# A change to a kernel

A Trainium2 kernel in raw Bass. Each change is traced through the code before it is run; then its result is given, and at the end why.

## The inputs

From the reference program:

~~~python
kernel_name = 'mk_sandwich_d1_jaxref_r8_9dc564'
~~~

The reference program's inputs, by name, type and shape:

~~~text
L0_attn_x: float32 [8, 256, 128]
L0_attn_W_qkv: float32 [128, 384]
L0_attn_b_qkv: float32 [384]
L0_attn_W_out: float32 [128, 128]
L0_attn_b_out: float32 [128]
L0_attn_rel_bias: float32 [257, 16]
L0_ffn_w1_w: float32 [512, 128]
L0_ffn_w1_s: float32 [512]
L0_ffn_w2_w: float32 [512, 128]
L0_ffn_w2_s: float32 [512]
L0_ffn_h1_w: float32 [512, 512]
L0_ffn_h1_s: float32 [512]
L0_ffn_h2_w: float32 [512, 512]
L0_ffn_h2_s: float32 [512]
L0_ffn_w3_w: float32 [128, 512]
L0_ffn_w3_s: float32 [128]
~~~

## The kernel

This version passes the check below. Parts that the changes do not touch are left out, as marked.

~~~python
import concourse.bass as bass
from concourse import mybir
from contextlib import ExitStack
F32 = mybir.dt.float32
F32R = mybir.dt.float32r
I32 = mybir.dt.int32
AX = mybir.AxisListType
ALU = mybir.AluOpType
ACT = mybir.ActivationFunctionType
B, S, D = 8, 256, 128
H, DK = 16, 8
HID = 512
P = 128
EPS = 1e-5
TOK = B * S
NT = TOK // P
TPB = S // P
MAX_REL = 128
REL = 2 * MAX_REL + 1
WIN = P + S
EXT = WIN + P - 1
CH = 512
NCH = TOK // CH
TPC = CH // P
BPC = CH // S
NK = HID // P
PAIRS = H // 2
GROUPS = H // 4
HALF = H // 2
PARTS = 4
KROWS = PARTS * DK
VC = DK + 1
PRING = 4
RANGES = 2
RPAIRS = PAIRS // RANGES
W1, W2, W_H1, W_H2, W3 = 0, HID, 2 * HID, 2 * HID + NK * HID, 2 * HID + 2 * NK * HID
WCOLS = W3 + NK * D
WPIECE = 512
GSLOTS = 3
UNITS = ((0, 2), (2, 2), (4, 4), (8, 4), (12, 4))
NU = len(UNITS)
UNIT_OF = (0, 1, 2, 2, 3, 3, 4, 4)
SLOT_HEAD = [s + HALF * k for s in range(PAIRS) for k in range(2)]
BY_PE = (7,)
BY_DVE = (2, 5)
LOW_AT_SLOT = {2 * s + k: 2 * i + k for i, s in enumerate(BY_PE) for k in range(2)}
def windows(ap, start, step, count, width):
    return bass.AP(tensor=ap.tensor, offset=ap.offset + start, ap=[list(ap.ap[0]), [step, count], [1, width]])
# ... lines 49 to 57 left out
def build(nc, x, wq, wk, wv, bqk, bv, wo, bo, ext, w1, s1, w2, s2, h1, h1s, h2, h2s, w3, w3s,
          ident_in, out):
    ctx = ExitStack()
    with ctx:
        def sb(name, shape, dt=F32):
            return ctx.enter_context(nc.sbuf_tensor(name, shape, dt))
        def sem(name):
            return ctx.enter_context(nc.semaphore(name))
        ident = sb("ident", [P, P])
# ... lines 67 to 74 left out
        xs = sb("xs", [P, NT, D])
# ... lines 76 to 78 left out
        mhalf = sb("mhalf", [P, TPC])
        table_loaded = sb("table_loaded", [P, 1])
        xn = sb("xn", [P, TPC, D])
        xT = sb("xT", [P, CH])
# ... lines 83 to 93 left out
        raw = sb("raw", [P, H, WIN])
        hi_at, lo_at = 0, H * WIN
        rows_at = lo_at + 2 * len(BY_PE) * WIN
        room = sb("room", [P, max(rows_at + 4 * PAIRS * S, 2 * NK * CH * (GSLOTS + 1))], F32R)
        table_hi = room[:, hi_at:lo_at].rearrange("p (h c) -> p h c", h=H)
        table_lo = room[:, lo_at:rows_at].rearrange("p (h c) -> p h c", h=2 * len(BY_PE))
        q_rows = room[:, rows_at:rows_at + 2 * PAIRS * S].rearrange("p (a h n) -> p a h n", a=2, h=PAIRS)
        k_rows = room[:, rows_at + 2 * PAIRS * S:rows_at + 4 * PAIRS * S].rearrange(
            "p (a h n) -> p a h n", a=2, h=PAIRS)
        g_parts = room[:, 0:2 * NK * CH * GSLOTS].rearrange("p (a q k n) -> p a q k n", a=2, q=GSLOTS, k=NK)
        a1_parts = room[:, 2 * NK * CH * GSLOTS:2 * NK * CH * (GSLOTS + 1)].rearrange(
            "p (a k n) -> p a k n", a=2, k=NK)
        vx = sb("vx", [P, NT, H, VC])
        mx = sb("mx", [P, RANGES, TPB, 2, RPAIRS])
        mrow = sb("mrow", [2 * RPAIRS, RANGES, S], F32R)
# ... lines 109 to 124 left out
        hs = sb("hs", [P, 4, NK])
        w3s_sb = sb("w3s_sb", [P, 1])
        act_f = ring[:, 0:2 * NK * CH].rearrange("p (a k n) -> p a k n", a=2, k=NK)
        gate = raw[:, :, :].rearrange("p h c -> p (h c)")[:, 0:2 * CH].rearrange("p (a n) -> p a n", a=2)
        y3T = y_and_z[:, 0:CH]
        x_norm = (xn[:, 0:2, :], xn[:, 2:4, :], y_and_z[:, :].rearrange("p (t d) -> p t d", t=TPC), xn, xn)
        place = [ctx.enter_context(nc.psum_tensor(f"place{i}", [P, 2, 2 * S], F32)) for i in range(3)]
        pv = ctx.enter_context(nc.psum_tensor("pv", [P, 512], F32))
        misc = ctx.enter_context(nc.psum_tensor("misc", [P, 512], F32))
        bank = [place[0][:, 0, :], place[0][:, 1, :], place[1][:, 0, :], place[1][:, 1, :],
                place[2][:, 0, :], place[2][:, 1, :], pv[:, :], misc[:, :]]
        TBANK, QBANK, KBANK, VBANK = (0, 4, 0, 7, 7), (1, 6, 1, 7, 7), (2, 7, 0, 7, 7), (3, 5, 6, 7, 7)
        GBANK = ((0, 1), (2, 3))
        HBANK = ((4, 5, 6, 4), (5, 6, 4, 5))
        def max_tile(i):
            return place[1 + i % 2 if i < PAIRS else i % 3]
        def score_tile(i):
            return place[i % 3]
        SHARED = PAIRS - 2
        q_first = nc.dram_tensor("q_first", (PARTS, P, S), F32, kind="Internal").ap()
        k_first = nc.dram_tensor("k_first", (PARTS, P, S), F32, kind="Internal").ap()
        q_dram = nc.dram_tensor("q_parts", (2, P, TOK), F32, kind="Internal").ap()
        k_dram = nc.dram_tensor("k_parts", (3, P, TOK), F32, kind="Internal").ap()
# ... lines 148 to 167 left out
        rstd_set = sem("rstd_set")
# ... lines 169 to 211 left out
        up_ready = sem("up_ready")
        silu_done = sem("silu_done")
        gate_set = sem("gate_set")
        g_hi_act = sem("g_hi_act")
        g_lo_pool = sem("g_lo_pool")
        g_hi_dve = sem("g_hi_dve")
        g_lo_dve = sem("g_lo_dve")
        a1_ready = sem("a1_ready")
        a1_set = sem("a1_set")
        a1_hi_set = sem("a1_hi_set")
        a1_lo_set = sem("a1_lo_set")
        a2_ready = sem("a2_ready")
        a2_set = sem("a2_set")
        a2_hi_set = sem("a2_hi_set")
        a2_lo_set = sem("a2_lo_set")
        y3_ready = sem("y3_ready")
        y3T_set = sem("y3T_set")
        y3_back = sem("y3_back")
        y3_set = sem("y3_set")
        y3_norm = sem("y3_norm")
        out_set = sem("out_set")
        out_done = sem("out_done")
        block = ctx.enter_context(nc.Block())
        def layer_parts(c, i, k):
            if i == 0:
                return a1_parts[:, 0, k, :], a1_parts[:, 1, k, :]
            return g_parts[:, 0, c % GSLOTS, k, :], g_parts[:, 1, c % GSLOTS, k, :]
        ZERO_DMAS = 2
        MROW_DMAS = 2
        PARTS_OUT = 4 * 16
        FIRST_DMAS = 4
        SECOND_DMAS = 8
        ROW_DMAS = 8
        POST_MOMENTS = 2 * NU
        TABLE_BY_ACT = 6
        scale = float(1.0 / DK ** 0.5)
        def matrix_of(piece):
            return sum(piece * WPIECE >= at for at in (W2, W_H1, W_H2, W3))
        WPIECES = WCOLS // WPIECE
        HIGH_AT = ((0, 1, 2), (3, 4), (5, 6), (7, 8), (9, 10), (), (), ())
        LOW_AT = ((), (0,), (1,), (2, 3), (7, 4), (8, 5), (9, 6), (10,))
        POOL_PIECES = 7
        GPLACE = (0, 1, 1, 0)
        def biases_by(pairs, b, s):
            return b * len(pairs) + sum(i <= s for i in pairs)
        BY_ACT = tuple(s for s in range(PAIRS) if s not in BY_PE + BY_DVE)
        def wait_max_place(eng, i):
            if 2 <= i < PAIRS:
                eng.wait_ge(ms_read, i - 1)
            elif i == PAIRS:
                eng.wait_ge(ms_read, PAIRS)
            elif i > PAIRS:
                eng.wait_ge(exp_done, i - PAIRS)
        def wait_score_place(eng, i):
            if i == 0:
                eng.wait_ge(qk_lo_set, 6)
            elif i == 1:
                eng.wait_ge(ms_read, PAIRS - 1)
# ... lines 270 to 290 left out
        def _(sp):
# ... lines 292 to 389 left out
                    sp.wait_ge(st_ready, b * PAIRS + PAIRS)
                    load_rows(b + 2, 1)
            ov = out.rearrange("(t p) d -> p t d", p=P)
            for c in range(NCH):
                sp.wait_ge(out_set, c + 1)
                sp.dma_start(ov[:, c * TPC:(c + 1) * TPC, :], xs[:, c * TPC:(c + 1) * TPC, :]).then_inc(out_done, 16)
            sp.wait_ge(out_done, NCH * 16)
        @block.gpsimd
        def _(pool):
            nc.gpsimd.memset(mhalf[:, :], -0.5).then_inc(const_set, 1)
            nc.gpsimd.memset(zeros[:, :].bitcast(F32), 0.0).then_inc(ones_set, 1)
            nc.gpsimd.memset(ones[:, :].bitcast(F32), 1.0).then_inc(ones_set, 1)
            nc.gpsimd.memset(vx[:, :, :, DK:VC], 1.0).then_inc(const_set, 1)
            pool.wait_ge(const_set, 2)
            def inv_std(n, width, at=0):
                pool.wait_ge(var_set, n)
                nc.gpsimd.tensor_tensor(rstd[:, at:at + width], mv[:, at:at + width, 1], mhalf[:, 0:width],
                                        ALU.pow).then_inc(rstd_set, 1)
            def x_inv_std(u):
                inv_std(u + 1, UNITS[u][1], UNITS[u][0])
            def table_high(s):
                pool.wait_ge(raw_in[s], 16)
                nc.gpsimd.tensor_copy(table_hi[:, 2 * s:2 * s + 2, :],
                                      raw[:, 2 * s:2 * s + 2, :]).then_inc(table_hi_pool, 1)
            x_inv_std(0)
            x_inv_std(1)
            x_inv_std(2)
            x_inv_std(3)
            for s in range(TABLE_BY_ACT, PAIRS):
                table_high(s)
            for i, s in enumerate(BY_PE):
                pool.wait_ge(table_hi_pool, s - TABLE_BY_ACT + 1)
                nc.gpsimd.tensor_tensor(table_lo[:, 2 * i:2 * i + 2, :], raw[:, 2 * s:2 * s + 2, :],
                                        table_hi[:, 2 * s:2 * s + 2, :].bitcast(F32),
                                        ALU.subtract).then_inc(table_lo_set, 1)
            x_inv_std(4)
            for b in range(B - 2):
                inv_std(b * 2 + NU + 1, TPB)
                inv_std(b * 2 + NU + 2, TPB)
            def weights_low(piece):
                cols = slice(piece * WPIECE, (piece + 1) * WPIECE)
                pool.wait_ge(w_hi_set, piece + 1)
                nc.gpsimd.tensor_tensor(w_lo[:, cols], w_lo[:, cols], w_hi[:, cols].bitcast(F32),
                                        ALU.subtract).then_inc(w_lo_set, 1)
            def gate_low(c):
                for k in range(0, NK, 2):
                    pool.wait_ge(g_hi_act, c * (NK // 2) + k // 2 + 1)
                    hi, lo = layer_parts(c, 1, k)
                    nc.gpsimd.tensor_tensor(lo, act_f[:, GPLACE[c], k, :], hi.bitcast(F32),
                                            ALU.subtract).then_inc(g_lo_pool, 1)
            for piece in range(POOL_PIECES):
                weights_low(piece)
            inv_std((B - 2) * 2 + NU + 1, TPB)
            inv_std((B - 2) * 2 + NU + 2, TPB)
            gate_low(0)
            gate_low(1)
            gate_low(2)
            inv_std((B - 1) * 2 + NU + 1, TPB)
            inv_std((B - 1) * 2 + NU + 2, TPB)
            gate_low(3)
            for c in range(NCH):
                inv_std(c + NU + 2 * B + 1, TPC)
        @block.vector
        def _(dve):
            nc.vector.memset(blank[:, :].bitcast(F32), 0.0).then_inc(blank_set, 1)
            def moments(src, tiles, base, at=0):
                for t in range(tiles):
                    last = nc.vector.bn_stats(stats[:, t, :], src(t))
                last.then_inc(dve_order, 1)
                dve.wait_ge(dve_order, base + 1)
                for t in range(tiles):
                    last = nc.vector.bn_aggr(mv[:, at + t, :], stats[:, t, :])
                last.then_inc(dve_order, 1)
                dve.wait_ge(dve_order, base + 2)
                var = mv[:, at:at + tiles, 1]
                nc.vector.tensor_scalar(var, var, EPS, None, ALU.add).then_inc(var_set, 1)
            def normalize(dst, src, t, at=0):
                return nc.vector.tensor_scalar(dst, src, mv[:, at + t, 0:1], rstd[:, at + t:at + t + 1],
                                               ALU.subtract, ALU.mult)
# ... lines 469 to 532 left out
            def weigh(b, it):
                dve.wait_ge(o_ready, b * TPB + it + 1)
                heads = misc[:, :].rearrange("p (h c) -> p h c", h=H)
                n = b * 6 + base + 1 + it
                nc.vector.reciprocal(rsum[:, :], heads[:, :, DK]).then_inc(dve_order, 1)
                dve.wait_ge(dve_order, n)
                nc.vector.tensor_tensor(
                    on[:, it, :].rearrange("p (h d) -> p h d", h=H), heads[:, :, 0:DK],
                    rsum[:, :].rearrange("p (h o) -> p h o", o=1).broadcast_to((P, H, DK)),
                    ALU.mult).then_inc(on_set, 1)
# ... lines 543 to 561 left out
            def second_norm(b):
                dve.wait_ge(rstd_set, b * 2 + NU + 2)
                if b > 0:
                    dve.wait_ge(zT_ready, b)
                for t in range(TPB):
                    last = normalize(z[:, t, :], xs[:, b * TPB + t, :], t)
                last.then_inc(z_set, 1)
            def z_low(b):
                dve.wait_ge(z_hi_set, b + 1)
                tok = slice(b * S, (b + 1) * S)
                nc.vector.tensor_tensor(z_parts[:, 1, tok], misc[:, 0:S], z_parts[:, 0, tok].bitcast(F32),
                                        ALU.subtract).then_inc(z_lo_set, 1)
# ... lines 574 to 621 left out
            dve.wait_ge(w_low_max_set, WPIECES)
            nc.vector.tensor_reduce(w_low_top[:, :], w_low_max[:, :], AX.X, ALU.max).then_inc(w_low_top_set, 1)
            dve.wait_ge(w_low_row, 1)
            nc.vector.tensor_reduce(w_low_any[:, :], bank[0][0:1, 0:P], AX.X, ALU.max).then_inc(w_low_any_set, 1)
            base3 = base + 6 * B
            def layer_low(c, i, tiles=range(NK)):
                for k in tiles:
                    dve.wait_ge((a1_hi_set, a2_hi_set)[i], c * NK + (k + 1))
                    hi, lo = layer_parts(c, i, k)
                    nc.vector.tensor_tensor(lo, act_f[:, i, k, :], hi.bitcast(F32),
                                            ALU.subtract).then_inc((a1_lo_set, a2_lo_set)[i], 1)
            dve.wait_ge(scales_in, 80)
            def gates(c):
                def split(k):
                    n = c * (NK // 2) + k // 2 + 1
                    hi, lo = layer_parts(c, 1, k)
                    tile = act_f[:, GPLACE[c], k, :]
                    dve.wait_ge(gate_set, c * NK + k + 1)
                    nc.vector.tensor_copy(hi, tile).then_inc(g_hi_dve, 1)
                    dve.wait_ge(g_hi_dve, n)
                    nc.vector.tensor_tensor(lo, tile, hi.bitcast(F32), ALU.subtract).then_inc(g_lo_dve, 1)
                for k in range(NK):
                    dve.wait_ge(silu_done, c * NK + (k + 1))
                    if c == 2:
                        dve.wait_ge((g_lo_pool, g_lo_dve)[k % 2], NK // 2 + k // 2 + 1)
                    if c == 3:
                        dve.wait_ge(a1_lo_set, NK + k + 1)
                    nc.vector.scalar_tensor_tensor(
                        out=act_f[:, GPLACE[c], k, :], in0=bank[GBANK[k % 2][1]], scalar=hs[:, 1, k:k + 1],
                        in1=gate[:, k % 2, :], op0=ALU.mult, op1=ALU.mult).then_inc(gate_set, 1)
                    if k == 2:
                        split(1)
                split(3)
            gates(0)
            weigh(B - 1, 0)
            gates(1)
            weigh(B - 1, 1)
            layer_low(0, 0)
            gates(2)
            attn_moments(B - 1)
            layer_low(0, 1, (0, 1))
            residual(B - 1)
            layer_low(0, 1, (2, 3))
            second_norm(B - 1)
            layer_low(1, 0)
            z_low(B - 1)
            layer_low(1, 1)
            gates(3)
            def last_norm(c):
                dve.wait_ge(y3_set, c + 1)
                moments(lambda t: xn[:, t, :], TPC, c * 2 + base3)
                dve.wait_ge(rstd_set, c + (NU + 2 * B + 1))
                for t in range(TPC):
                    last = normalize(xn[:, t, :], xn[:, t, :], t)
                last.then_inc(y3_norm, 1)
                dve.wait_ge(y3_norm, c + 1)
                xc = xs[:, c * TPC:(c + 1) * TPC, :]
                nc.vector.tensor_tensor(xc, xc, xn[:, :, :], ALU.add).then_inc(out_set, 1)
            last_norm(0)
            for c in range(2, NCH):
                layer_low(c, 0)
                layer_low(c, 1)
                last_norm(c - 1)
            last_norm(NCH - 1)
        @block.scalar
        def _(act):
            for dst, src in ((wq_sb, wq), (wk_sb, wk), (bq_sb, bqk)):
# ... lines 689 to 693 left out
            def keep_xT(u):
                act.wait_ge(xnT_ready, u + 1)
                if u == 4:
                    act.wait_ge(v_ready, 4)
                nc.scalar.copy(xT_of[u], bank[TBANK[u]][:, 0:UNITS[u][1] * P]).then_inc(xT_set, 1)
            def q_and_k_high(u, i):
                act.wait_ge((q_ready, k_ready)[i], u + 1)
# ... lines 701 to 742 left out
            def keep_weighted(b, g):
                act.wait_ge(pv_ready, b * GROUPS + (g + 1))
                nc.scalar.copy(oT[:, b % 2, g, :], reverse(pv[:, 0:S])).then_inc(oT_set, 1)
            def keep_onT(b):
                act.wait_ge(onT_ready, b + 1)
                nc.scalar.copy(onT[:, :], misc[:, 0:S]).then_inc(onT_set, 1)
            def keep_zT(b):
                act.wait_ge(zT_ready, b + 1)
                nc.scalar.copy(z_parts[:, 0, b * S:(b + 1) * S], misc[:, 0:S]).then_inc(z_hi_set, 1)
            def weights_high(piece):
                act.wait_ge(ffn_w_in[matrix_of(piece)], 16)
                cols = slice(piece * WPIECE, (piece + 1) * WPIECE)
                nc.scalar.copy(w_hi[:, cols], w_lo[:, cols]).then_inc(w_hi_set, 1)
# ... lines 756 to 795 left out
                            weights_high(piece)
            keep_zT(B - 2)
            keep_weighted(B - 1, GROUPS - 1)
            act.wait_ge(scales_in, 80)
            def gates(c):
                def high(k):
                    act.wait_ge(gate_set, c * NK + (k + 1))
                    nc.scalar.copy(layer_parts(c, 1, k)[0], act_f[:, GPLACE[c], k, :]).then_inc(g_hi_act, 1)
                for k in range(NK):
                    act.wait_ge(up_ready, c * NK + (k + 1))
                    if c * NK + k >= 2:
                        act.wait_ge(gate_set, c * NK + (k - 1))
                    nc.scalar.activation(gate[:, k % 2, :], bank[GBANK[k % 2][0]], ACT.Silu,
                                         scale=hs[:, 0, k:k + 1]).then_inc(silu_done, 1)
                    if k % 2 == 1:
                        high(k - 1)
            def gates_split(n):
                act.wait_ge(g_lo_pool, n * NK // 2)
                act.wait_ge(g_lo_dve, n * NK // 2)
            def layer(c, i, first=False):
                ready, done, hi_set, lo_set = ((a1_ready, a1_set, a1_hi_set, a1_lo_set),
                                               (a2_ready, a2_set, a2_hi_set, a2_lo_set))[i]
                for k in range(NK):
                    act.wait_ge(ready, c * NK + (k + 1))
                    if not first:
                        act.wait_ge(lo_set, c * NK + (k - NK + 1))
                    nc.scalar.activation(act_f[:, i, k, :], bank[HBANK[i][k]], ACT.Gelu,
                                         scale=hs[:, 2 + i, k:k + 1]).then_inc(done, 1)
                    act.wait_ge(done, c * NK + (k + 1))
                    nc.scalar.copy(layer_parts(c, i, k)[0], act_f[:, i, k, :]).then_inc(hi_set, 1)
            def keep_y3T(c):
                act.wait_ge(y3_ready, c + 1)
                nc.scalar.mul(y3T[:, :], bank[7], w3s_sb[:, 0:1]).then_inc(y3T_set, 1)
            def keep_y3(c, first=False):
                act.wait_ge(y3_back, c + 1)
                if not first:
                    act.wait_ge(out_set, c)
                nc.scalar.copy(xn[:, :, :].rearrange("p t d -> p (t d)"), bank[7]).then_inc(y3_set, 1)
            gates(0)
            gates(1)
            gates_split(1)
            layer(0, 0, first=True)
            keep_onT(B - 1)
            gates(2)
            gates_split(3)
            layer(0, 1, first=True)
            layer(1, 0)
            keep_zT(B - 1)
            layer(1, 1)
            keep_y3T(0)
            gates(3)
            keep_y3(0, first=True)
            gates_split(NCH)
            for c in range(2, NCH):
                layer(c, 0)
                keep_y3T(c - 1)
                layer(c, 1)
                keep_y3(c - 1)
            keep_y3T(NCH - 1)
            keep_y3(NCH - 1)
        @block.tensor
        def _(pe):
            mm = nc.tensor.matmul
            def stream(o, weights, columns, count):
                for _ in range(count):
                    mm(o[:, 0:2 * P], weights[:, :], windows(columns[:, :], 0, 0, 2, P), start=True, stop=True,
                       skip_group_check=True)
# ... lines 863 to 973 left out
            def back(b, it):
                if it == 0:
                    pe.wait_ge(oT_set, b * GROUPS + GROUPS)
                else:
                    pe.wait_ge(on_set, b * TPB + it)
                for g in range(GROUPS):
                    last = nc.tensor.transpose(misc[:, g * P:(g + 1) * P], oT[:, b % 2, g, it * P:(it + 1) * P],
                                               ident[:, :])
                last.then_inc(o_ready, 1)
            def heads_T(b):
                pe.wait_ge(on_set, b * TPB + TPB)
                for it in range(TPB):
                    last = nc.tensor.transpose(misc[:, it * P:(it + 1) * P], on[:, it, :], ident[:, :])
                last.then_inc(onT_ready, 1)
            def project(b):
                pe.wait_ge(onT_set, b + 1)
                for it in range(TPB):
                    last = mm(misc[:, it * P:(it + 1) * P], onT[:, it * P:(it + 1) * P], wo_sb[:, :],
                              start=True, stop=True)
                last.then_inc(y_ready, 1)
            def norm_T(b):
                pe.wait_ge(z_set, b + 1)
                for it in range(TPB):
                    last = nc.tensor.transpose(misc[:, it * P:(it + 1) * P], z[:, it, :], ident[:, :])
                last.then_inc(zT_ready, 1)
# ... lines 999 to 1086 left out
            pe.wait_ge(exp_done, B * PAIRS)
            mm(bank[0][0:1, 0:P], w_low_top[:, :], ident[:, :], start=True, stop=True).then_inc(w_low_row, 1)
            def product(o, weight, x, exact, first=True, last=True):
                hi, lo = x
                w = w_hi[:, weight]
                mm(o, w, hi, start=first, stop=False)
                done = mm(o, w, lo, start=False, stop=last and exact)
                if not exact:
                    mm(o, w_lo[:, weight], hi.bitcast(F32), start=False, stop=False)
                    done = mm(o, w_lo[:, weight], lo.bitcast(F32), start=False, stop=last)
                return done
            def columns(at, j, k, width):
                return slice(at + j * width + k * P, at + j * width + (k + 1) * P)
            def gates(c, exact):
                zc = [z_parts[:, a, c * CH:(c + 1) * CH] for a in range(2)]
                for k in range(NK):
                    if c * NK + k >= 2:
                        pe.wait_ge(gate_set, c * NK + k - 1)
                    product(bank[GBANK[k % 2][0]], columns(W1, 0, k, HID), zc, exact)
                    product(bank[GBANK[k % 2][1]], columns(W2, 0, k, HID), zc, exact).then_inc(up_ready, 1)
            def layer1(c, exact, first=False):
                pe.wait_ge(g_hi_act, c * (NK // 2) + NK // 2)
                pe.wait_ge(g_lo_pool, c * (NK // 2) + NK // 2)
                pe.wait_ge(g_lo_dve, c * (NK // 2) + NK // 2)
                for k in range(NK):
                    if k < 2 and not first:
                        pe.wait_ge(a2_set, c * NK + (k - 1))
                    if k == 3:
                        pe.wait_ge(a1_set, c * NK + 1)
                    for j in range(NK):
                        last = product(bank[HBANK[0][k]], columns(W_H1, j, k, HID), layer_parts(c, 1, j), exact,
                                       first=(j == 0), last=(j == NK - 1))
                    last.then_inc(a1_ready, 1)
            def layer2(c, exact):
                for k in range(NK):
                    if k < 3:
                        pe.wait_ge(a1_set, c * NK + (k + 2))
                    else:
                        pe.wait_ge(a2_set, c * NK + 1)
                    for j in range(NK):
                        if k == 0:
                            pe.wait_ge(a1_lo_set, c * NK + (j + 1))
                        last = product(bank[HBANK[1][k]], columns(W_H2, j, k, HID), layer_parts(c, 0, j), exact,
                                       first=(j == 0), last=(j == NK - 1))
                    last.then_inc(a2_ready, 1)
            def layer3(c, exact, first=False):
                if not first:
                    pe.wait_ge(y3_set, c)
                for j in range(NK):
                    pe.wait_ge(a2_lo_set, c * NK + (j + 1))
                    last = product(bank[7], columns(W3, j, 0, D), layer_parts(c, 1, j), exact,
                                       first=(j == 0), last=(j == NK - 1))
                last.then_inc(y3_ready, 1)
            def tokens_back(c):
                pe.wait_ge(y3T_set, c + 1)
                for t in range(TPC):
                    last = nc.tensor.transpose(bank[7][:, t * P:(t + 1) * P], y3T[:, t * P:(t + 1) * P], ident[:, :])
                last.then_inc(y3_back, 1)
            def ffn(exact):
                gates(0, exact)
                pe.wait_ge(z_lo_set, B - 1)
                back(B - 1, 0)
                gates(1, exact)
                back(B - 1, 1)
                layer1(0, exact, first=True)
                heads_T(B - 1)
                gates(2, exact)
                project(B - 1)
                layer2(0, exact)
                layer1(1, exact)
                pe.wait_ge(y_read, B)
                norm_T(B - 1)
                layer2(1, exact)
                pe.wait_ge(z_hi_set, B)
                pe.wait_ge(z_lo_set, B)
                layer3(0, exact, first=True)
                gates(3, exact)
                tokens_back(0)
                for c in range(2, NCH):
                    layer1(c, exact)
                    layer3(c - 1, exact)
                    layer2(c, exact)
                    tokens_back(c - 1)
                layer3(NCH - 1, exact)
                tokens_back(NCH - 1)
            pe.wait_ge(w_hi_set, WPIECES)
            pe.wait_ge(w_lo_set, POOL_PIECES)
            pe.wait_ge(w_lo_dve, WPIECES - POOL_PIECES)
# ... lines 1175 to 1181 left out
def kernel(**inputs):
# ... lines 1183 to 1193 left out
    tiles = lambda v: v.reshape(NK, P).T
# ... lines 1195 to 1209 left out
    args = [nc.dram_tensor(k, v.shape, mybir.dt.from_np(v.dtype), kind="ExternalInput").ap() for k, v in arrays.items()]
    out = nc.dram_tensor("out", (TOK, D), F32, kind="ExternalOutput").ap()
# ... lines 1212 to 1215 left out
~~~

## The check

Each version is built for the chip and then run in the instruction-level simulator with its race detector on. The run must end, and the outputs must be finite and agree with the reference within bounds. A version can fail by a data race, a semaphore race, a deadlock, NaN or inf, wrong values, a read of memory that it has not written, or a refusal by the build. The simulator fills memory that was never written with NaN and refuses most reads of bytes that still belong to an earlier tile.

## Change 1, to the kernel above

~~~diff
--- before.py
+++ after.py
@@ -36,7 +36,9 @@
 W1, W2, W_H1, W_H2, W3 = 0, HID, 2 * HID, 2 * HID + NK * HID, 2 * HID + 2 * NK * HID
 WCOLS = W3 + NK * D
 WPIECE = 512
-GSLOTS = 3
+SLOTS = 4
+G_SLOT, A1_SLOT, A2_SLOT = (0, 1, 3, 0), (3, 2, 2, 1), (0, 1, 3, 2)
+G_HALF, A1_HALF, A2_HALF = (0, 1, 1, 1), (0, 1, 0, 1), (0, 0, 0, 1)
 UNITS = ((0, 2), (2, 2), (4, 4), (8, 4), (12, 4))
 NU = len(UNITS)
 UNIT_OF = (0, 1, 2, 2, 3, 3, 4, 4)
@@ -94,15 +96,13 @@
         raw = sb("raw", [P, H, WIN])
         hi_at, lo_at = 0, H * WIN
         rows_at = lo_at + 2 * len(BY_PE) * WIN
-        room = sb("room", [P, max(rows_at + 4 * PAIRS * S, 2 * NK * CH * (GSLOTS + 1))], F32R)
+        room = sb("room", [P, max(rows_at + 4 * PAIRS * S, 2 * NK * CH * SLOTS)], F32R)
         table_hi = room[:, hi_at:lo_at].rearrange("p (h c) -> p h c", h=H)
         table_lo = room[:, lo_at:rows_at].rearrange("p (h c) -> p h c", h=2 * len(BY_PE))
         q_rows = room[:, rows_at:rows_at + 2 * PAIRS * S].rearrange("p (a h n) -> p a h n", a=2, h=PAIRS)
         k_rows = room[:, rows_at + 2 * PAIRS * S:rows_at + 4 * PAIRS * S].rearrange(
             "p (a h n) -> p a h n", a=2, h=PAIRS)
-        g_parts = room[:, 0:2 * NK * CH * GSLOTS].rearrange("p (a q k n) -> p a q k n", a=2, q=GSLOTS, k=NK)
-        a1_parts = room[:, 2 * NK * CH * GSLOTS:2 * NK * CH * (GSLOTS + 1)].rearrange(
-            "p (a k n) -> p a k n", a=2, k=NK)
+        ffn_parts = room[:, 0:2 * NK * CH * SLOTS].rearrange("p (q a k n) -> p q a k n", a=2, q=SLOTS, k=NK)
         vx = sb("vx", [P, NT, H, VC])
         mx = sb("mx", [P, RANGES, TPB, 2, RPAIRS])
         mrow = sb("mrow", [2 * RPAIRS, RANGES, S], F32R)
@@ -135,7 +135,9 @@
                 place[2][:, 0, :], place[2][:, 1, :], pv[:, :], misc[:, :]]
         TBANK, QBANK, KBANK, VBANK = (0, 4, 0, 7, 7), (1, 6, 1, 7, 7), (2, 7, 0, 7, 7), (3, 5, 6, 7, 7)
         GBANK = ((0, 1), (2, 3))
-        HBANK = ((4, 5, 6, 4), (5, 6, 4, 5))
+        A1_BANK = ((4, 5, 6, 0), (1, 2, 3, 4), (4, 5, 6, 4), (5, 6, 0, 1))
+        A2_BANK = ((5, 6, 4, 5), (6, 4, 5, 6), (2, 3, 4, 5), (6, 0, 1, 2))
+        Y3_BANK, BACK_BANK = (3, 4), (5, 6)
         def max_tile(i):
             return place[1 + i % 2 if i < PAIRS else i % 3]
         def score_tile(i):
@@ -214,7 +216,6 @@
         gate_set = sem("gate_set")
         g_hi_act = sem("g_hi_act")
         g_lo_pool = sem("g_lo_pool")
-        g_hi_dve = sem("g_hi_dve")
         g_lo_dve = sem("g_lo_dve")
         a1_ready = sem("a1_ready")
         a1_set = sem("a1_set")
@@ -227,15 +228,17 @@
         y3_ready = sem("y3_ready")
         y3T_set = sem("y3T_set")
         y3_back = sem("y3_back")
+        last_y3_ready = [sem(f"last_y3_ready{h}") for h in range(2)]
+        last_y3T_set = [sem(f"last_y3T_set{h}") for h in range(2)]
+        last_back = [sem(f"last_back{h}") for h in range(2)]
         y3_set = sem("y3_set")
         y3_norm = sem("y3_norm")
         out_set = sem("out_set")
         out_done = sem("out_done")
         block = ctx.enter_context(nc.Block())
-        def layer_parts(c, i, k):
-            if i == 0:
-                return a1_parts[:, 0, k, :], a1_parts[:, 1, k, :]
-            return g_parts[:, 0, c % GSLOTS, k, :], g_parts[:, 1, c % GSLOTS, k, :]
+        def parts_of(slot, k):
+            return ffn_parts[:, slot, 0, k, :], ffn_parts[:, slot, 1, k, :]
+        LAST = NCH - 1
         ZERO_DMAS = 2
         MROW_DMAS = 2
         PARTS_OUT = 4 * 16
@@ -251,7 +254,8 @@
         HIGH_AT = ((0, 1, 2), (3, 4), (5, 6), (7, 8), (9, 10), (), (), ())
         LOW_AT = ((), (0,), (1,), (2, 3), (7, 4), (8, 5), (9, 6), (10,))
         POOL_PIECES = 7
-        GPLACE = (0, 1, 1, 0)
+        def wait_gate_low(eng, c, k):
+            eng.wait_ge((g_lo_pool, g_lo_dve)[k % 2], c * (NK // 2) + k // 2 + 1)
         def biases_by(pairs, b, s):
             return b * len(pairs) + sum(i <= s for i in pairs)
         BY_ACT = tuple(s for s in range(PAIRS) if s not in BY_PE + BY_DVE)
@@ -390,10 +394,11 @@
                     sp.wait_ge(st_ready, b * PAIRS + PAIRS)
                     load_rows(b + 2, 1)
             ov = out.rearrange("(t p) d -> p t d", p=P)
-            for c in range(NCH):
+            for c in range(NCH + 1):
+                first, tiles = (c * TPC, TPC) if c < LAST else (LAST * TPC + (c - LAST) * TPB, TPB)
                 sp.wait_ge(out_set, c + 1)
-                sp.dma_start(ov[:, c * TPC:(c + 1) * TPC, :], xs[:, c * TPC:(c + 1) * TPC, :]).then_inc(out_done, 16)
-            sp.wait_ge(out_done, NCH * 16)
+                sp.dma_start(ov[:, first:first + tiles, :], xs[:, first:first + tiles, :]).then_inc(out_done, 16)
+            sp.wait_ge(out_done, (NCH + 1) * 16)
         @block.gpsimd
         def _(pool):
             nc.gpsimd.memset(mhalf[:, :], -0.5).then_inc(const_set, 1)
@@ -433,9 +438,9 @@
                                         ALU.subtract).then_inc(w_lo_set, 1)
             def gate_low(c):
                 for k in range(0, NK, 2):
-                    pool.wait_ge(g_hi_act, c * (NK // 2) + k // 2 + 1)
-                    hi, lo = layer_parts(c, 1, k)
-                    nc.gpsimd.tensor_tensor(lo, act_f[:, GPLACE[c], k, :], hi.bitcast(F32),
+                    pool.wait_ge(g_hi_act, c * NK + k + 1)
+                    hi, lo = parts_of(G_SLOT[c], k)
+                    nc.gpsimd.tensor_tensor(lo, act_f[:, G_HALF[c], k, :], hi.bitcast(F32),
                                             ALU.subtract).then_inc(g_lo_pool, 1)
             for piece in range(POOL_PIECES):
                 weights_low(piece)
@@ -443,12 +448,14 @@
             inv_std((B - 2) * 2 + NU + 2, TPB)
             gate_low(0)
             gate_low(1)
-            gate_low(2)
             inv_std((B - 1) * 2 + NU + 1, TPB)
             inv_std((B - 1) * 2 + NU + 2, TPB)
+            gate_low(2)
             gate_low(3)
-            for c in range(NCH):
+            for c in range(LAST):
                 inv_std(c + NU + 2 * B + 1, TPC)
+            for half in range(2):
+                inv_std(LAST + half + NU + 2 * B + 1, TPB, half * TPB)
         @block.vector
         def _(dve):
             nc.vector.memset(blank[:, :].bitcast(F32), 0.0).then_inc(blank_set, 1)
@@ -625,46 +632,44 @@
             nc.vector.tensor_reduce(w_low_any[:, :], bank[0][0:1, 0:P], AX.X, ALU.max).then_inc(w_low_any_set, 1)
             base3 = base + 6 * B
             def layer_low(c, i, tiles=range(NK)):
+                slot, half = ((A1_SLOT, A1_HALF), (A2_SLOT, A2_HALF))[i]
                 for k in tiles:
                     dve.wait_ge((a1_hi_set, a2_hi_set)[i], c * NK + (k + 1))
-                    hi, lo = layer_parts(c, i, k)
-                    nc.vector.tensor_tensor(lo, act_f[:, i, k, :], hi.bitcast(F32),
+                    hi, lo = parts_of(slot[c], k)
+                    nc.vector.tensor_tensor(lo, act_f[:, half[c], k, :], hi.bitcast(F32),
                                             ALU.subtract).then_inc((a1_lo_set, a2_lo_set)[i], 1)
             dve.wait_ge(scales_in, 80)
             def gates(c):
-                def split(k):
-                    n = c * (NK // 2) + k // 2 + 1
-                    hi, lo = layer_parts(c, 1, k)
-                    tile = act_f[:, GPLACE[c], k, :]
-                    dve.wait_ge(gate_set, c * NK + k + 1)
-                    nc.vector.tensor_copy(hi, tile).then_inc(g_hi_dve, 1)
-                    dve.wait_ge(g_hi_dve, n)
-                    nc.vector.tensor_tensor(lo, tile, hi.bitcast(F32), ALU.subtract).then_inc(g_lo_dve, 1)
+                def low(k):
+                    dve.wait_ge(g_hi_act, c * NK + k + 1)
+                    hi, lo = parts_of(G_SLOT[c], k)
+                    nc.vector.tensor_tensor(lo, act_f[:, G_HALF[c], k, :], hi.bitcast(F32),
+                                            ALU.subtract).then_inc(g_lo_dve, 1)
                 for k in range(NK):
                     dve.wait_ge(silu_done, c * NK + (k + 1))
                     if c == 2:
-                        dve.wait_ge((g_lo_pool, g_lo_dve)[k % 2], NK // 2 + k // 2 + 1)
+                        dve.wait_ge(a1_lo_set, NK + k + 1)
                     if c == 3:
-                        dve.wait_ge(a1_lo_set, NK + k + 1)
+                        wait_gate_low(dve, 2, k)
                     nc.vector.scalar_tensor_tensor(
-                        out=act_f[:, GPLACE[c], k, :], in0=bank[GBANK[k % 2][1]], scalar=hs[:, 1, k:k + 1],
+                        out=act_f[:, G_HALF[c], k, :], in0=bank[GBANK[k % 2][1]], scalar=hs[:, 1, k:k + 1],
                         in1=gate[:, k % 2, :], op0=ALU.mult, op1=ALU.mult).then_inc(gate_set, 1)
                     if k == 2:
-                        split(1)
-                split(3)
+                        low(1)
+                low(3)
             gates(0)
             weigh(B - 1, 0)
             gates(1)
             weigh(B - 1, 1)
             layer_low(0, 0)
-            gates(2)
+            layer_low(1, 0)
             attn_moments(B - 1)
             layer_low(0, 1, (0, 1))
             residual(B - 1)
             layer_low(0, 1, (2, 3))
             second_norm(B - 1)
-            layer_low(1, 0)
             z_low(B - 1)
+            gates(2)
             layer_low(1, 1)
             gates(3)
             def last_norm(c):
@@ -677,12 +682,28 @@
                 dve.wait_ge(y3_norm, c + 1)
                 xc = xs[:, c * TPC:(c + 1) * TPC, :]
                 nc.vector.tensor_tensor(xc, xc, xn[:, :, :], ALU.add).then_inc(out_set, 1)
+            def end_norm(half):
+                n, at = LAST + half, half * TPB
+                dve.wait_ge(last_back[half], 1)
+                tokens = bank[BACK_BANK[half]].rearrange("p (t d) -> p t d", t=TPC)
+                moments(lambda t: tokens[:, t, :], TPB, n * 2 + base3, at)
+                dve.wait_ge(rstd_set, n + (NU + 2 * B + 1))
+                for t in range(TPB):
+                    last = normalize(xn[:, at + t, :], tokens[:, t, :], t, at)
+                last.then_inc(y3_norm, 1)
+                dve.wait_ge(y3_norm, n + 1)
+                first = LAST * TPC + at
+                xc = xs[:, first:first + TPB, :]
+                nc.vector.tensor_tensor(xc, xc, xn[:, at:at + TPB, :], ALU.add).then_inc(out_set, 1)
             last_norm(0)
-            for c in range(2, NCH):
-                layer_low(c, 0)
-                layer_low(c, 1)
-                last_norm(c - 1)
-            last_norm(NCH - 1)
+            layer_low(2, 0)
+            layer_low(3, 0)
+            layer_low(2, 1)
+            last_norm(1)
+            layer_low(3, 1)
+            last_norm(2)
+            for half in range(2):
+                end_norm(half)
         @block.scalar
         def _(act):
             for dst, src in ((wq_sb, wq), (wk_sb, wk), (bq_sb, bqk)):
@@ -796,33 +817,43 @@
                             weights_high(piece)
             keep_zT(B - 2)
             keep_weighted(B - 1, GROUPS - 1)
+            nc.scalar.activation(table_loaded[:, :], mhalf[:, 0:1], ACT.Silu)
             act.wait_ge(scales_in, 80)
             def gates(c):
                 def high(k):
                     act.wait_ge(gate_set, c * NK + (k + 1))
-                    nc.scalar.copy(layer_parts(c, 1, k)[0], act_f[:, GPLACE[c], k, :]).then_inc(g_hi_act, 1)
+                    nc.scalar.copy(parts_of(G_SLOT[c], k)[0], act_f[:, G_HALF[c], k, :]).then_inc(g_hi_act, 1)
                 for k in range(NK):
                     act.wait_ge(up_ready, c * NK + (k + 1))
                     if c * NK + k >= 2:
                         act.wait_ge(gate_set, c * NK + (k - 1))
                     nc.scalar.activation(gate[:, k % 2, :], bank[GBANK[k % 2][0]], ACT.Silu,
                                          scale=hs[:, 0, k:k + 1]).then_inc(silu_done, 1)
-                    if k % 2 == 1:
+                    if k > 0:
                         high(k - 1)
-            def gates_split(n):
-                act.wait_ge(g_lo_pool, n * NK // 2)
-                act.wait_ge(g_lo_dve, n * NK // 2)
-            def layer(c, i, first=False):
-                ready, done, hi_set, lo_set = ((a1_ready, a1_set, a1_hi_set, a1_lo_set),
-                                               (a2_ready, a2_set, a2_hi_set, a2_lo_set))[i]
+                high(NK - 1)
+            def layer(c, i):
+                ready, done, hi_set, slot, half, at = (
+                    (a1_ready, a1_set, a1_hi_set, A1_SLOT, A1_HALF, A1_BANK),
+                    (a2_ready, a2_set, a2_hi_set, A2_SLOT, A2_HALF, A2_BANK))[i]
                 for k in range(NK):
                     act.wait_ge(ready, c * NK + (k + 1))
-                    if not first:
-                        act.wait_ge(lo_set, c * NK + (k - NK + 1))
-                    nc.scalar.activation(act_f[:, i, k, :], bank[HBANK[i][k]], ACT.Gelu,
-                                         scale=hs[:, 2 + i, k:k + 1]).then_inc(done, 1)
+                    if i == 0 and c < 2:
+                        wait_gate_low(act, c, k)
+                    elif i == 0 and c == 2:
+                        act.wait_ge(a2_lo_set, NK + k + 1)
+                    elif i == 0:
+                        wait_gate_low(act, 3, k)
+                    elif c == 0:
+                        act.wait_ge(a1_lo_set, k + 1)
+                    elif c == 1:
+                        act.wait_ge(a2_lo_set, k + 1)
+                    else:
+                        act.wait_ge(a1_lo_set, c * NK + k + 1)
+                    tile = act_f[:, half[c], k, :]
+                    nc.scalar.activation(tile, bank[at[c][k]], ACT.Gelu, scale=hs[:, 2 + i, k:k + 1]).then_inc(done, 1)
                     act.wait_ge(done, c * NK + (k + 1))
-                    nc.scalar.copy(layer_parts(c, i, k)[0], act_f[:, i, k, :]).then_inc(hi_set, 1)
+                    nc.scalar.copy(parts_of(slot[c], k)[0], tile).then_inc(hi_set, 1)
             def keep_y3T(c):
                 act.wait_ge(y3_ready, c + 1)
                 nc.scalar.mul(y3T[:, :], bank[7], w3s_sb[:, 0:1]).then_inc(y3T_set, 1)
@@ -831,28 +862,32 @@
                 if not first:
                     act.wait_ge(out_set, c)
                 nc.scalar.copy(xn[:, :, :].rearrange("p t d -> p (t d)"), bank[7]).then_inc(y3_set, 1)
+            def keep_last_y3T(half):
+                act.wait_ge(last_y3_ready[half], 1)
+                nc.scalar.mul(xT[:, half * S:(half + 1) * S], bank[Y3_BANK[half]][:, 0:S],
+                              w3s_sb[:, 0:1]).then_inc(last_y3T_set[half], 1)
             gates(0)
             gates(1)
-            gates_split(1)
-            layer(0, 0, first=True)
+            layer(0, 0)
             keep_onT(B - 1)
+            layer(1, 0)
+            layer(0, 1)
+            keep_zT(B - 1)
             gates(2)
-            gates_split(3)
-            layer(0, 1, first=True)
-            layer(1, 0)
-            keep_zT(B - 1)
             layer(1, 1)
             keep_y3T(0)
             gates(3)
             keep_y3(0, first=True)
-            gates_split(NCH)
-            for c in range(2, NCH):
-                layer(c, 0)
-                keep_y3T(c - 1)
-                layer(c, 1)
-                keep_y3(c - 1)
-            keep_y3T(NCH - 1)
-            keep_y3(NCH - 1)
+            layer(2, 0)
+            keep_y3T(1)
+            layer(3, 0)
+            layer(2, 1)
+            keep_y3(1)
+            layer(3, 1)
+            keep_y3T(2)
+            keep_y3(2)
+            for half in range(2):
+                keep_last_y3T(half)
         @block.tensor
         def _(pe):
             mm = nc.tensor.matmul
@@ -1097,78 +1132,116 @@
                 return done
             def columns(at, j, k, width):
                 return slice(at + j * width + k * P, at + j * width + (k + 1) * P)
-            def gates(c, exact):
+            def gate(c, k, exact):
                 zc = [z_parts[:, a, c * CH:(c + 1) * CH] for a in range(2)]
-                for k in range(NK):
-                    if c * NK + k >= 2:
-                        pe.wait_ge(gate_set, c * NK + k - 1)
-                    product(bank[GBANK[k % 2][0]], columns(W1, 0, k, HID), zc, exact)
-                    product(bank[GBANK[k % 2][1]], columns(W2, 0, k, HID), zc, exact).then_inc(up_ready, 1)
-            def layer1(c, exact, first=False):
-                pe.wait_ge(g_hi_act, c * (NK // 2) + NK // 2)
-                pe.wait_ge(g_lo_pool, c * (NK // 2) + NK // 2)
-                pe.wait_ge(g_lo_dve, c * (NK // 2) + NK // 2)
-                for k in range(NK):
-                    if k < 2 and not first:
-                        pe.wait_ge(a2_set, c * NK + (k - 1))
-                    if k == 3:
-                        pe.wait_ge(a1_set, c * NK + 1)
-                    for j in range(NK):
-                        last = product(bank[HBANK[0][k]], columns(W_H1, j, k, HID), layer_parts(c, 1, j), exact,
-                                       first=(j == 0), last=(j == NK - 1))
-                    last.then_inc(a1_ready, 1)
-            def layer2(c, exact):
-                for k in range(NK):
-                    if k < 3:
-                        pe.wait_ge(a1_set, c * NK + (k + 2))
-                    else:
-                        pe.wait_ge(a2_set, c * NK + 1)
-                    for j in range(NK):
-                        if k == 0:
-                            pe.wait_ge(a1_lo_set, c * NK + (j + 1))
-                        last = product(bank[HBANK[1][k]], columns(W_H2, j, k, HID), layer_parts(c, 0, j), exact,
-                                       first=(j == 0), last=(j == NK - 1))
-                    last.then_inc(a2_ready, 1)
+                if c == 2 and k < 2:
+                    pe.wait_ge(a1_set, (5, 7)[k])
+                elif c * NK + k >= 2:
+                    pe.wait_ge(gate_set, c * NK + k - 1)
+                product(bank[GBANK[k % 2][0]], columns(W1, 0, k, HID), zc, exact)
+                product(bank[GBANK[k % 2][1]], columns(W2, 0, k, HID), zc, exact).then_inc(up_ready, 1)
+            def layer1(c, k, exact):
+                free = (((None, 0), (None, 0), (None, 0), (gate_set, 7)),
+                        ((gate_set, 7), (gate_set, 8), (gate_set, 8), (a1_set, 1)),
+                        ((a2_set, 6), (a2_set, 7), (a2_set, 8), (a1_set, 9)),
+                        ((a1_set, 10), (a1_set, 11), (gate_set, 15), (gate_set, 15)))[c][k]
+                if free[0] is not None:
+                    pe.wait_ge(free[0], free[1])
+                for j in range(NK):
+                    if k == 0:
+                        wait_gate_low(pe, c, j)
+                    last = product(bank[A1_BANK[c][k]], columns(W_H1, j, k, HID), parts_of(G_SLOT[c], j), exact,
+                                   first=(j == 0), last=(j == NK - 1))
+                last.then_inc(a1_ready, 1)
+            def layer2(c, k, exact):
+                free = (((a1_set, 2), (a1_set, 3), (a1_set, 8), (a2_set, 1)),
+                        ((a2_set, 2), (a2_set, 3), (a2_set, 4), (a2_set, 5)),
+                        ((gate_set, 16), (gate_set, 16), (a1_set, 12), (a1_set, 13)),
+                        ((a1_set, 14), (a1_set, 15), (a1_set, 16), (a2_set, 9)))[c][k]
+                pe.wait_ge(free[0], free[1])
+                for j in range(NK):
+                    if k == 0:
+                        pe.wait_ge(a1_lo_set, c * NK + (j + 1))
+                    last = product(bank[A2_BANK[c][k]], columns(W_H2, j, k, HID), parts_of(A1_SLOT[c], j), exact,
+                                   first=(j == 0), last=(j == NK - 1))
+                last.then_inc(a2_ready, 1)
             def layer3(c, exact, first=False):
                 if not first:
                     pe.wait_ge(y3_set, c)
                 for j in range(NK):
                     pe.wait_ge(a2_lo_set, c * NK + (j + 1))
-                    last = product(bank[7], columns(W3, j, 0, D), layer_parts(c, 1, j), exact,
-                                       first=(j == 0), last=(j == NK - 1))
+                    last = product(bank[7], columns(W3, j, 0, D), parts_of(A2_SLOT[c], j), exact,
+                                   first=(j == 0), last=(j == NK - 1))
                 last.then_inc(y3_ready, 1)
+            def last_layer3(exact):
+                pe.wait_ge(a2_set, 2 * NK + 3)
+                def part(half, j):
+                    x = [p[:, half * S:(half + 1) * S] for p in parts_of(A2_SLOT[LAST], j)]
+                    return product(bank[Y3_BANK[half]][:, 0:S], columns(W3, j, 0, D), x, exact,
+                                   first=(j == 0), last=(j == NK - 1))
+                for half in range(2):
+                    for j in range(NK - 1):
+                        pe.wait_ge(a2_lo_set, LAST * NK + (j + 1))
+                        part(half, j)
+                pe.wait_ge(a2_lo_set, NCH * NK)
+                for half in range(2):
+                    part(half, NK - 1).then_inc(last_y3_ready[half], 1)
             def tokens_back(c):
                 pe.wait_ge(y3T_set, c + 1)
                 for t in range(TPC):
                     last = nc.tensor.transpose(bank[7][:, t * P:(t + 1) * P], y3T[:, t * P:(t + 1) * P], ident[:, :])
                 last.then_inc(y3_back, 1)
+            def last_tokens_back(half):
+                pe.wait_ge(a2_set, 2 * NK + 4 + half)
+                pe.wait_ge(last_y3T_set[half], 1)
+                for t in range(TPB):
+                    at = half * S + t * P
+                    last = nc.tensor.transpose(bank[BACK_BANK[half]][:, t * P:(t + 1) * P], xT[:, at:at + P],
+                                               ident[:, :])
+                last.then_inc(last_back[half], 1)
+            def with_gates(layer, c, g, exact):
+                for k in range(NK):
+                    layer(c, k, exact)
+                    if k < 2:
+                        gate(g, 2 + k, exact)
+                        if g == 1 and k == 1:
+                            back(B - 1, 1)
+            def whole(layer, c, exact, outputs=range(NK)):
+                for k in outputs:
+                    layer(c, k, exact)
             def ffn(exact):
-                gates(0, exact)
+                whole(gate, 0, exact)
                 pe.wait_ge(z_lo_set, B - 1)
                 back(B - 1, 0)
-                gates(1, exact)
-                back(B - 1, 1)
-                layer1(0, exact, first=True)
+                whole(gate, 1, exact, (0, 1))
+                with_gates(layer1, 0, 1, exact)
                 heads_T(B - 1)
-                gates(2, exact)
+                whole(layer1, 1, exact)
                 project(B - 1)
-                layer2(0, exact)
-                layer1(1, exact)
+                whole(layer2, 0, exact)
                 pe.wait_ge(y_read, B)
                 norm_T(B - 1)
-                layer2(1, exact)
+                whole(gate, 2, exact, (0, 1))
+                with_gates(layer2, 1, 2, exact)
                 pe.wait_ge(z_hi_set, B)
                 pe.wait_ge(z_lo_set, B)
                 layer3(0, exact, first=True)
-                gates(3, exact)
+                whole(gate, 3, exact, (0, 1))
                 tokens_back(0)
-                for c in range(2, NCH):
-                    layer1(c, exact)
-                    layer3(c - 1, exact)
-                    layer2(c, exact)
-                    tokens_back(c - 1)
-                layer3(NCH - 1, exact)
-                tokens_back(NCH - 1)
+                with_gates(layer1, 2, 3, exact)
+                layer3(1, exact)
+                whole(layer1, 3, exact)
+                whole(layer2, 2, exact, (0, 1))
+                tokens_back(1)
+                whole(layer2, 2, exact, (2, 3))
+                whole(layer2, 3, exact, (0, 1))
+                layer3(2, exact)
+                whole(layer2, 3, exact, (2,))
+                tokens_back(2)
+                whole(layer2, 3, exact, (3,))
+                last_layer3(exact)
+                for half in range(2):
+                    last_tokens_back(half)
             pe.wait_ge(w_hi_set, WPIECES)
             pe.wait_ge(w_lo_set, POOL_PIECES)
             pe.wait_ge(w_lo_dve, WPIECES - POOL_PIECES)
~~~

### Trace

1. Hunks in order.
 - Constants: four slots in `room`, with `G_SLOT`, `A1_SLOT`, `A2_SLOT` and the act_f halves `G_HALF`, `A1_HALF`, `A2_HALF`.
 - `ffn_parts` replaces `g_parts`/`a1_parts`.
 - Bank tables `A1_BANK`, `A2_BANK`, `Y3_BANK`, `BACK_BANK`.
 - `g_hi_dve` is dropped; six last-chunk semaphores are added.
 - SP: five output DMAs.
 - Pool: `gate_low` counts per k, `gate_low(2)` moves after the last `inv_std` pair, and the last chunk has two half `inv_std`.
 - DVE: `low`, a new order, `end_norm`.
 - ACT: an early Silu, `high` for every k, new waits, `keep_last_y3T` into `xT`.
 - PE: per-k functions and a new schedule.

2. Space. The old `room` held 2*4*512*(3+1) = 16384 words in its second term; the new one has 2*4*512*4, the same. No growth.

3. Slots, life by life. Slot 0: g0, a2_0, g3, (A2_SLOT[0]=0), a2_0 read by layer3(0). Slot 1: g1, a2_1, a1_3. Slot 3: a1_0, g2, a2_2. Slot 2: a1_1, a1_2, a2_3. The questions are whether each rewrite follows the PE reads.
 - a2_0 hi over g0: ACT waits `a2_ready` >= 1, which PE increments after layer1(0), the reader of g0. PE matmuls complete in program order. Closed.
 - g3 over a2_0: the `high` of gates(3) waits gate_set 13, which follows silu_done 13, up_ready 13, and gate(3,0) is after layer3(0) on PE. Closed.
 - a2_1 over g1: a2_ready 5 follows layer1(1). Closed.
 - g2 over a1_0: up_ready 9 follows layer2(0) on PE. Closed.
 - a1_2 over a1_1: a1_ready 9 follows layer2(1). Closed.
 - a1_3 over a2_1 in slot 1: layer1(3) follows layer3(1) on PE. Closed.
 - a2_2 over g2 in slot 3: layer2(2) follows layer1(2). Closed.
 - a2_3 over a1_2 in slot 2: layer2(3) follows layer2(2). Closed.
 - First writes over the tables and rows in `room`: slot 1 spans words 4096–8191, slot 3 12288–16383. PE waits `exp_done, B * PAIRS` before the FFN, so score reads are past. `wait_ge` on that count also covers the last row loads, which scores consumed. Gates(1) wrote other bytes before, yet all are behind the same wait.

4. act_f halves. Half 0: g0, a1_0, a1_2, a2_0, a2_1, a2_2. Half 1: g1, g2, g3, a1_1, a1_3, a2_3.
 - Order on half 0: g0, a1_0, a2_0, a2_1, a1_2, a2_2. a1_0 tile k waits `wait_gate_low(act, 0, k)`; a2_0 waits a1_lo k+1; a2_1 waits a2_lo k+1; a1_2 waits `a2_lo_set, NK + k + 1`; a2_2 waits a1_lo 8+k+1. Each is the last reader of the tile.
 - Half 1: g1, a1_1 (waits gate low 1), g2 (DVE waits a1_lo NK+k+1, all of which precede on its own queue), g3 (waits gate low 2), a1_3 (waits gate low 3), a2_3 (waits a1_lo 12+k+1). Closed.
 - `hi` reads: the ACT copy of a tile precedes the lo subtraction, which waits hi. A g rewrite by DVE of g3 follows gate low 2, which followed g_hi_act. Closed.

5. Bank tables against PE waits, with last readers.
 - layer1(0): banks 4,5,6,0. The first three were freed before the FFN by the attention; the old code also entered layer1(0) on 4,5,6 with `first=True`, after gates_hi waits that imply ACT progress past attention. Here PE has up_ready → silu_done → gate_set order, and wait_gate_low, so ACT is past keep_weighted and exp. Bank 0 at k=3: gate g=1, k=2 runs after layer1(0,0) and its ACT Silu reads bank 0; gate_set 7 follows silu 7. Closed.
 - layer1(1): 1 needs gate_set 7 (gate 1, k=2 DVE read of bank 1). 2,3 need gate_set 8. Bank 4 needs a1_set 1. Closed.
 - layer2(0): 5 (a1_set 2), 6 (a1_set 3), 4 (a1_set 8: a1_1 k=3 in bank 4), 5 (a2_set 1). Closed.
 - gate(2,0): banks 0,1 need a1_set 4 (bank 0) and 5 (bank 1); wait is 5. gate(2,1): banks 2,3 need 6,7; wait is 7. Later gate(2,2) waits gate_set 9, gate(2,3) 10.
 - layer2(1): 6 (a2_set 2), 4 (a2_set 3), 5 (a2_set 4), 6 (a2_set 5). Closed.
 - gate(3,0): gate_set 11; (3,1): 12; (3,2): 13; (3,3): 14. Closed.
 - layer1(2): 4,5,6 with a2_set 6,7,8 (a2_1: 6→5, 4→6, 5→7, 6→8). The value 6 frees bank 4, 7 frees 5, 8 frees 6; bank 4 again with a1_set 9. Closed.
 - layer1(3): 5 (a1_set 10), 6 (11), 0 and 1 (gate_set 15, gate(3,2) on banks 0,1). Closed.
 - layer2(2): 2,3 (gate_set 16), 4 (a1_set 12, a1_2 k=3), 5 (a1_set 13). Closed.
 - layer2(3): 6 (14), 0 (15), 1 (16), 2 (a2_set 9). Closed.
 - last_layer3: banks 3 and 4 hold a2_2 k=1,2, so a2_set 11 = 2*NK+3. Back banks 5, 6: a2_2 k=3 gives 12, a2_3 k=0 gives 13; the wait is 12+half. Closed.
 - Two groups open at once in last_layer3 lie in different banks, so no bit is cleared across them.

6. Bank 7 (misc). PE order: back(0), back(1), heads_T, project, norm_T, layer3(0).
 - back(1) follows gate 1 k=3 and waits on_set; heads_T waits on_set; project waits onT_set; norm_T waits y_read. Layer3 waits z_hi and z_lo. layer3(1) waits y3_set 1, layer3(2) y3_set 2. tokens_back waits y3T_set. Closed.

7. Deadlock. Does DVE order match?
 - DVE: gates(0), weigh 0, gates(1), weigh 1, layer_low(0,0), layer_low(1,0), attn_moments, ... PE heads_T needs weigh 1, and weigh 1 needs back(1), which is issued after layer1(0,1) and gate(1,3). layer1(0,0) needs gate low 0 only. gates(1) k=2 needs gate(1,2) after layer1(0,0). Its second step, layer1(0,1), has no wait. Closed.
 - ACT: layer(0,0) k=3 needs PE layer1(0,3), gate_set 7. ACT then keep_onT needs heads_T, needs weigh 1. Then layer(1,0): PE layer1(1) is before project. PE layer1(1,3) waits a1_set 1; project waits onT_set, set. ACT layer(1,0) waits gate low 1. DVE layer_low(1,0) before attn_moments (y_ready, presumably) is after layer1(1) on PE. Closed.
 - layer(0,1): needs a1_lo; layer2(0,2) waits a1_set 8, done by then. DVE residual between layer_low(0,1) parts needs project, earlier than layer2(0). second_norm needs Pool inv_std; Pool order: gate_low(0), gate_low(1), inv_std, inv_std, gate_low(2). The second needs residual's var_set, which does not need gate_low(2). Closed.
 - norm_T waits z_set; keep_zT(B-1) follows layer(0,1) on ACT; DVE z_low then gates(2). PE gate(2) after norm_T. layer2(1,0) waits a2_set 2 and a1_lo. ACT gates(2) runs before layer(1,1); gate(2,2) on PE comes after layer2(1,0), whose bank-6 read by ACT is later; layer2(1,1) waits a2_set 3 only, and layer2(1,3) waits a2_set 5, after gate(2,3). Closed.8. Deadlock in the tail, by hand.
 - PE prints `layer3(2, exact)`, `whole(layer2, 3, exact, (2,))`, `tokens_back(2)`, `whole(layer2, 3, exact, (3,))`.
 - `tokens_back(2)` waits `y3T_set` >= 3. Its increments come only from `keep_y3T(c)`; `keep_last_y3T` uses `last_y3T_set`.
 - ACT prints `keep_y3(1)`, `layer(3, 1)`, `keep_y3T(2)`, so only keep_y3T(0) and keep_y3T(1) lie before `layer(3, 1)`, and `y3T_set` is 2 there.
 - `layer(3, 1)` runs k = 0..3, each waiting `a2_ready` >= 3*4+k+1. The last needs 16.
 - PE increments `a2_ready` once per layer2 output: 4 + 4 + 4 for chunks 0–2, then k = 0, 1, 2 of chunk 3, giving 15 before `tokens_back(2)`. The 16th comes from layer2(3, 3), after it on the same in-order stream.
 - ACT therefore waits for 16 and PE waits for 3, each behind the other. Could another engine raise either? No: `a2_ready` rises only in layer2 and `y3T_set` only in `keep_y3T`.

9. Is the cycle reached? Earlier points: layer3(2) waits y3_set 2, given by `keep_y3(1)` before `layer(3, 1)`, and a2_lo 12, given by DVE `layer_low(2, 1)`. `keep_y3(1)` waits out_set 1, from last_norm(0). layer2(3, 2) needs a1_set 16, from `layer(3, 0)`. All are satisfied, so both engines arrive.

10. Remaining places. `keep_last_y3T` writes `xT`, whose attention use is over. The DVE `end_norm` reads PSUM after `last_back`, with `mv` and `rstd` at matching offsets. SP's fifth DMA matches out_set 5. The omitted `attn_moments` and `residual` are not needed for the finding. Slot and bank orders found no race, so the forecast is a hang on every schedule: PE at `tokens_back(2)`, ACT at `layer(3, 1)` k = 3.

Verdict before the run: it deadlocks (chance of passing: 3 in 100).

### Result

The version deadlocked.

~~~text
DeadlockException: Deadlock detected!
simulate(): machine quiescent with 44 timeline(s) still parked — deadlock:
  core 0 I-1187: parked on SemWait { wait: SyncWait { sync_type: semaphore, id: 200, ant_name: Some("a2_hi_set"), wait_mode: sem_ge_imm, wait_value: Some(16), wait_reg: None }, receive_overhead_ns: 7 }
  core 0 I-1978: parked on SemWait { wait: SyncWait { sync_type: semaphore, id: 198, ant_name: Some("a2_ready"), wait_mode: sem_ge_imm, wait_value: Some(16), wait_reg: None }, receive_overhead_ns: 4 }
  core 0 I-321: parked on SemWait { wait: SyncWait { sync_type: semaphore, id: 213, ant_name: Some("out_set"), wait_mode: sem_ge_imm, wait_value: Some(3), wait_reg: None }, receive_overhead_ns: 0 }
[cut]
~~~

## Trying a fix

Step 8 found it. `a2_ready` at 16 is ACT at k = 3 of `layer(3, 1)`; `a2_hi_set` at 16 is DVE in `layer_low(3, 1)`, behind it; `out_set` at 3 is SP. The message is cut before PE. With ACT's order kept, the sixteenth increment must precede `tokens_back(2)` on PE.

~~~diff
--- before.py
+++ after.py
@@ -1237,7 +1237,6 @@
                 whole(layer2, 3, exact, (0, 1))
                 layer3(2, exact)
-                whole(layer2, 3, exact, (2,))
+                whole(layer2, 3, exact, (2, 3))
                 tokens_back(2)
-                whole(layer2, 3, exact, (3,))
                 last_layer3(exact)
                 for half in range(2):
~~~

`layer2(3, 3)` waits only for `a2_set` 9, which `layer(2, 1)` gives, so `a2_ready` reaches 16 and ACT goes on to `keep_y3T(2)`, whose `y3_ready` 3 is already set. Bank 7 and `y3T` keep their order, and bank 2 is guarded as before. No count or space changes. The risk is a fault in the tail never run: the split `end_norm`, the halves of `xT`, or a race reported there. Its counts agree when traced. Chance of passing: 85 in 100.

The patched version passed the check.

The run confirms the cure: every wait was met and the tail, `end_norm` and the halves of `xT` included, raised no fault, though the patched version was not run on a chip. It cures the cycle, but gives up the planned place of `layer2(3, 3)` behind `tokens_back(2)`. `keep_y3T(2)` could instead move ahead of `layer(3, 1)` on ACT; no run tested that.

## Why change 1 failed

The rule comes from the code: neither of two in-order streams can pass its wait when the increment that each needs stands behind the other's wait.

Before the change PE ran `layer2(c, exact)` whole before `tokens_back(c - 1)`, and ACT ran `keep_y3T(c - 1)` before `layer(c, 1)`. A chip would hang too, as the Trainium skill's page on debugging hangs lists unsatisfiable semaphore waits as a cause; not run.

The trace in hindsight. The forecast was right. Steps 8 and 9 decided it. The printed messages do not show PE's wait. But ACT's wait for `a2_ready` 16 means that it had passed the wait for 15, so PE had issued `layer2(3, 2)`, and the next wait on PE is the one in `tokens_back(2)`. The failing run settles the tail hang and, since both engines got that far, the earlier liveness closed in step 7. Step 7 leaned on left-out lines for `attn_moments` ("presumably") and for the `var_set` of `residual`; step 3 on left-out attention code for the tables and rows in `room` being out of use; step 5 on left-out attention code for banks 4, 5 and 6 being free; step 10 on left-out lines for `xT`. The race questions past the hang were not reached in that run; the patched version ran through them, with PE's last outputs in its own order, and passed.

To carry over. When a change reorders steps on one in-order engine, list the order of each engine that it waits for beside it and count each semaphore at every wait, the last chunk included.
